# A change to a kernel

A Trainium2 kernel in raw Bass. Each change is traced through the code before it is run; then its result is given, and at the end why.

## The inputs

The reference program's inputs, by name, type and shape:

~~~text
L0_attn_x: float32 [8, 512, 256]
L0_attn_Wq: float32 [256, 256]
L0_attn_bq: float32 [256]
L0_attn_Wk: float32 [256, 256]
L0_attn_bk: float32 [256]
L0_attn_Wv: float32 [256, 256]
L0_attn_bv: float32 [256]
L0_ffn_gate_w: float32 [8, 256]
L0_ffn_gate_b: float32 [8]
L0_ffn_rms_w: float32 [8]
L0_ffn_w1: float32 [8, 256, 512]
L0_ffn_b1: float32 [8, 512]
L0_ffn_w2: float32 [8, 512, 256]
L0_ffn_b2: float32 [8, 256]
L1_attn_Wq: float32 [256, 16, 64]
L1_attn_Wkv_down: float32 [256, 64]
L1_attn_Wk_up: float32 [64, 16, 64]
L1_attn_Wv_up: float32 [64, 16, 64]
L1_attn_Wout: float32 [16, 64, 256]
L1_ffn_attention_mask: float32 [4, 1, 1024, 1024]
L1_ffn_position_ids: int32 [4, 1024]
L1_ffn_router_w: float32 [256, 1]
L1_ffn_router_b: float32 [1]
L1_ffn_wq: float32 [256, 256]
L1_ffn_wk: float32 [256, 256]
L1_ffn_wv: float32 [256, 256]
L1_ffn_wo: float32 [256, 256]
L1_ffn_w1: float32 [256, 1024]
L1_ffn_w2: float32 [1024, 256]
L1_ffn_ln1: float32 [256]
L1_ffn_ln2: float32 [256]
~~~

## The kernel

This version passes the check below. Parts that the changes do not touch are left out, as marked.

~~~python
from contextlib import ExitStack
import numpy as np
import concourse.bass as bass
from concourse import mybir
F32 = mybir.dt.float32
F16 = mybir.dt.float16
I32 = mybir.dt.int32
U32 = mybir.dt.uint32
ALU = mybir.AluOpType
ACT = mybir.ActivationFunctionType
AX = mybir.AxisListType
P = 128
BATCH, SEQ, D = 8, 512, 256
TILES = SEQ // P
KD = D // P
EXPERTS, EXPERT_HID = 8, 512
HID_TILES = EXPERTS * EXPERT_HID // P
# ... lines 18 to 24 left out
HEAD_STEPS = 106
# ... lines 26 to 29 left out
GATE_STEPS = 5 + RSQRT_STEPS + 8
STAGES = 2 * BATCH
# ... lines 32 to 51 left out
def layernorm_variance(dve, step, at, stats, col, var):
# ... lines 53 to 55 left out
    dve.tensor_tensor(gap, stats[:, :, 1], stats[:, :, 4], ALU.subtract).then_inc(step, 1)
# ... lines 57 to 66 left out
def layernorm_apply(dve, step, at, x4, y4, col, rstd):
    mean = col[:, 3, :]
    dve.wait_ge(step, at)
    for t in range(TILES):
        dve.tensor_scalar(y4[:, t, :], x4[:, t, :], mean[:, t:t + 1], rstd[:, t:t + 1],
                          ALU.subtract, ALU.mult).then_inc(step, 1)
def pool_variance(pool, step, at, stats, col, const, var, minus_half):
# ... lines 74 to 77 left out
    pool.tensor_tensor(gap, stats[:, :, 1], stats[:, :, 4], ALU.subtract).then_inc(step, 1)
# ... lines 79 to 105 left out
def split_matmul(pe, out, w_hi, w_lo, v_hi, v_lo, first, final):
    pe.matmul(out, w_hi, v_hi, start=first, stop=False)
# ... lines 108 to 121 left out
KEY_COLS = sum(SEQ - t * P for t in range(TILES))
# ... lines 123 to 125 left out
class LatentSources:
    def __init__(self, nc, stack, program, io):
        def sb(name, shape, dt=F32):
            return stack.enter_context(nc.sbuf_tensor(f"latent_{name}", shape, dt, side="right"))
        def sem(name):
            return program.enter_context(nc.semaphore(f"latent_{name}"))
# ... lines 132 to 147 left out
class RouterEarly:
# ... lines 149 to 151 left out
    def __init__(self, nc, stack):
        def sb(name, shape):
            return stack.enter_context(nc.sbuf_tensor(f"router_{name}", shape, F32))
# ... lines 155 to 159 left out
        self.rstd = sb("rstd", [P, BATCH * TILES])
# ... lines 161 to 174 left out
    def weigh(self, dve, step, at, x, col, scratch, slots):
# ... lines 176 to 178 left out
        dve.scalar_tensor_tensor(scratch[:, col % slots, :], x[:, b, t, :], self.ln_col[:, 3, col:col + 1],
                                 self.router[:, :], ALU.subtract, ALU.mult,
                                 accum_out=self.w_col[:, b, t:t + 1]).then_inc(step, 1)
def expert_and_head_layers(nc, keep, x, ident, early, sources, io):
    with ExitStack() as ctx:
        def sb(name, shape, dt=F32):
            return ctx.enter_context(nc.sbuf_tensor(name, shape, dt))
        def sem(name):
            return keep.enter_context(nc.semaphore(name))
        w1_hi = sb("w1_hi", [P, KD, HID_TILES * P], F16)
        w1_lo = sb("w1_lo", [P, KD, HID_TILES * P], F16)
        w2_hi = sb("w2_hi", [P, HID_TILES, D], F16)
        w2_lo = sb("w2_lo", [P, HID_TILES, D], F16)
# ... lines 192 to 197 left out
        b1_col = sb("b1_col", [P, HID_TILES])
# ... lines 199 to 230 left out
        def split_chunk_head(act, c):
            act.wait_ge(slot_in[c % SLOTS], 16 * (c // SLOTS + 1))
            if c == V_CHUNK:
                for k in range(KD):
                    last = act.activation(by_dim(chunks[c][2], k), staged_values(k), ACT.Copy, scale=WS)
                last.then_inc(chunk_head, 1)
                return
            act.activation(chunks[c][2], staged(c), ACT.Copy, scale=WS).then_inc(chunk_head, 1)
        def split_chunk_tail(dve, c):
            dve.wait_ge(chunk_head, c + 1)
            if c == V_CHUNK:
                for k in range(KD):
                    last = dve.scalar_tensor_tensor(by_dim(chunks[c][3], k), staged_values(k), WS,
                                                    by_dim(chunks[c][2], k), ALU.mult, ALU.subtract)
                last.then_inc(chunk_tail, 1)
                return
            dve.scalar_tensor_tensor(chunks[c][3], staged(c), WS, chunks[c][2], ALU.mult,
                                     ALU.subtract).then_inc(chunk_tail, 1)
        def chunks_at(ht):
            if ht % (EXPERT_HID // P) != 0:
                return []
            e = ht // (EXPERT_HID // P) + 1
            return [2 * e, 2 * e + 1] if e < EXPERTS else list(range(2 * EXPERTS, len(chunks)))
        b1_rows = sb("b1_rows", [HID_TILES, P])
        gate_rows = sb("gate_rows", [EXPERTS, D])
        b2_rows = sb("b2_rows", [EXPERTS, D])
        ones = sb("ones", [EXPERTS, 1])
        gate_t = sb("gate_t", [P, KD, EXPERTS])
        small_in = keep.software(nc.semaphore("small_in"))
        small_t = sem("small_t")
        small_out = sem("small_out")
        ones_set = sem("ones_set")
        SMALL_LOADS = 9
        GBUF = 4
        AHEAD = 3
        GROUP = 4
        y = sb("y", [P, TILES, D])
        y_hi = sb("y_hi", [P, 2, KD, SEQ], F16)
# ... lines 269 to 274 stand in the diff
        acc_sb = sb("acc_sb", [P, KD, SEQ])
        stats = sb("stats", [P, TILES, 6])
        ln_col = sb("ln_col", [P, 4, TILES])
        var = sb("var", [P, TILES])
        rstd = sb("rstd", [P, TILES])
        newton = sb("newton", [P, TILES])
        shift = sb("shift", [P, TILES])
        logit_rows = sb("logit_rows", [EXPERTS, SEQ])
        logit = sb("logit", [P, TILES, EXPERTS])
        logit_sq = sb("logit_sq", [P, TILES, EXPERTS])
        gate_c = sb("gate_c", [P, 6, TILES])
        half_gain = sb("half_gain", [P, TILES])
        qk = sb("qk", [P, 2 * D])
        qk_rot = sb("qk_rot", [P, 2 * D])
        rot = sb("rot", [P, 4, D])
        v_rows = sb("v_rows", [P, TILES, D])
        prod = sb("prod", [P, GROUP * HEADS * HEAD_DIM])
        score = sb("score", [P, TILES * HEADS, HEADS])
        s_col = sb("s_col", [P, 3, TILES * HEADS])
        o_rows = sb("o_rows", [P, TILES, D])
        hid = ctx.enter_context(nc.psum_tensor("hid", [P, 4, SEQ], F32))
        acc = ctx.enter_context(nc.psum_tensor("acc", [P, KD, SEQ], F32))
        turn = ctx.enter_context(nc.psum_tensor("turn", [P, 2, 512], F32))
        turn_rows = turn[:, :, :].rearrange("p a (b d) -> p (a b) d", d=D)
        norm_step = sem("norm_step")
        normed = sem("normed")
        y_turned = sem("y_turned")
        y_split = sem("y_split")
        up_done = sem("up_done")
        gelu_done = sem("gelu_done")
# ... lines 305 to 314 left out
        z_split = sem("z_split")
# ... lines 316 to 322 left out
        SECOND_PASS = [STAGES - 1 - BATCH_OF[::-1].index(b) for b in range(BATCH)]
# ... lines 324 to 327 left out
        PREP_AT = 22
        NEXT_AT = PREP_AT + 5
        LAG = AHEAD
# ... lines 331 to 335 left out
        SUM_PIECE = [SHIFT_PIECE[1] + 1, SHIFT_PIECE[1] + 2 + GROUPS * HALF]
        VALUE_PIECE = [SHIFT_PIECE[1] + 2 + GROUPS * t + t // HALF for t in range(TILES)]
        PIECES = VALUE_PIECE[-1] + GROUPS + 1
        QKV_HT = (*range(7, NEXT_AT), NEXT_AT + 3)
        Z_HT = range(2, PREP_AT - 6)
        ROWS_COST, SCORE_COST = 1.5, 1.06
        z_slot, qkv_slot, piece_slot = [], [], []
        clock = 0.0
        for b in range(BATCH):
            ready = (FIRST_PASS[b] + 1) * HID_TILES + Z_HT[0]
            at = max(ready, int(clock) - 7)
            if b > 0:
                while at > max(ready, qkv_slot[-1][-1] + 2) and at % HID_TILES not in Z_HT:
                    at -= 1
            while at % HID_TILES not in Z_HT or (b > 0 and at <= qkv_slot[-1][-1] + 1):
                at += 1
            z_slot.append(at)
            clock = max(clock, at + 7.0)
            tiles, slots = [], []
            for i in range(PIECES):
                if i in QKV_PIECE:
                    at = int(clock)
                    while at % HID_TILES not in QKV_HT:
                        at += 1
                    tiles.append(at)
                    clock = max(clock, at + 1.0)
                slots.append(int(clock))
                clock += ROWS_COST if i in QKV_PIECE else SCORE_COST
            qkv_slot.append(tiles)
            piece_slot.append(slots)
# ... lines 366 to 378 stand in the diff
                    pe.wait_ge(gelu_done, 2 * (n * HID_TILES + ht - 3))
                cols = slice(ht * P, (ht + 1) * P)
                for k in range(KD):
                    last = split_matmul(pe, hid[:, ht % 4, :], w1_hi[:, k, cols], w1_lo[:, k, cols],
                                        y_hi[:, odd, k, :], y_lo[:, odd, k, :], k == 0, k == KD - 1)
                last.then_inc(up_done, 1)
            def down(ht):
                if ht == 0 and not first:
                    pe.wait_ge(acc_out, 2 * n)
                pe.wait_ge(tail_done, n * HID_TILES + ht + 1)
                for k in range(KD):
                    cols = slice(k * P, (k + 1) * P)
                    last = split_matmul(pe, acc[:, k, :], w2_hi[:, ht, cols], w2_lo[:, ht, cols],
                                        g_hi[:, ht % GBUF, :], g_lo[:, ht % GBUF, :],
                                        ht == 0, ht == HID_TILES - 1)
                last.then_inc(down_done, 1)
            for ht in range(AHEAD):
                up(ht)
            for ht in range(HID_TILES):
                slot = n * HID_TILES + ht
                if ht + AHEAD < HID_TILES:
                    up(ht + AHEAD)
                down(ht)
                if ht == 0 and not first:
                    pe.wait_ge(*freed)
                    turn_acc(pe, n)
                    freed = (x_added, TILES * n)
                if ht == LOGIT_AT:
                    pe.wait_ge(*freed)
                    for k in range(KD):
                        last = split_matmul(pe, turn[0:EXPERTS, 0, :], gate_hi[:, k, :], gate_lo[:, k, :],
                                            y_hi[:, odd, k, :], y_lo[:, odd, k, :], k == 0, k == KD - 1)
                    last.then_inc(logit_done, 1)
                if ht == TURN_LOGIT_AT:
                    pe.wait_ge(gate_step, n * GATE_STEPS + 1)
                    for t in range(TILES):
                        last = pe.transpose(turn[:, 1, t * EXPERTS:(t + 1) * EXPERTS],
                                            logit_rows[:, t * P:(t + 1) * P], ident[0:EXPERTS, 0:EXPERTS])
                    last.then_inc(logit_turned, 1)
                    freed = (gate_step, n * GATE_STEPS + 2)
                for b in range(BATCH):
                    if slot == z_slot[b] + 4:
# ... lines 421 to 430 stand in the diff
                                for a, (zz, ww) in enumerate(((z_hi, wqkv_hi), (z_hi, wqkv_lo), (z_lo, wqkv_hi))):
                                    last = pe.matmul(out, zz[:, k, t * P:(t + 1) * P], ww[:, k, lo:hi],
                                                     start=(k == 0 and a == 0), stop=(k == KD - 1 and a == 2))
                        last.then_inc(qkv_done, 1)
                        freed = (head_step, HEAD_STEPS * b + tile_at(t) + 2)
                if ht == NEXT_AT and not last_stage:
# ... lines 437 to 443 stand in the diff
        def value_at(t):
            return 70 + 8 * t + 2 * (t // HALF)
        def turn_acc(pe, n):
            pe.wait_ge(acc_out, 2 * n)
            for t in range(TILES):
                for k in range(KD):
                    last = pe.transpose(turn_rows[:, t, k * P:(k + 1) * P],
                                        acc_sb[:, k, t * P:(t + 1) * P], ident[:, :])
            last.then_inc(acc_turned, 1)
        def copy_acc(act, n):
            act.wait_ge(down_done, n * HID_TILES)
            for k in range(KD):
                act.activation(acc_sb[:, k, :], acc[:, k, :], ACT.Identity, bias=b2_sum[:, k:k + 1],
                               scale=1.0 / WS).then_inc(acc_out, 1)
        def add_stage(dve, n, batch):
            dve.wait_ge(acc_turned, n)
            dve.wait_ge(gate_step, n * GATE_STEPS)
            for t in range(TILES):
                xt = x[:, batch, t, :]
                dve.scalar_tensor_tensor(xt, turn_rows[:, t, :], half_gain[:, t:t + 1], xt,
                                         ALU.mult, ALU.add).then_inc(x_added, 1)
        def gate_logits(act, n):
            act.wait_ge(logit_done, n + 1)
            act.activation(logit_rows[:, :], turn[0:EXPERTS, 0, :], ACT.Identity, bias=gate_bias[:, 0:1],
                           scale=1.0 / WS).then_inc(gate_step, 1)
        def gate_norm(dve, n, part):
            at = n * GATE_STEPS
            ms, r, t, mx = (gate_c[:, i, :] for i in (0, 1, 2, 3))
            wide = [P, TILES, EXPERTS]
# ... lines 473 to 475 left out
            dve.tensor_copy(logit[:, :, :], turn[:, 1, 0:TILES * EXPERTS].rearrange("p (t e) -> p t e", t=TILES)
# ... lines 477 to 484 left out
        def gate_shift(dve, at, r, mx, wide):
# ... lines 486 to 494 left out
            dve.tensor_tensor(logit[:, :, :], logit[:, :, :], mx.unsqueeze(2).to_broadcast(wide),
                              ALU.subtract).then_inc(gate_step, 1)
# ... lines 497 to 507 left out
        def split_turned(dve, hi, lo, turned, count, split, at):
            dve.wait_ge(turned, count)
            for k in range(KD):
                dve.tensor_copy(hi[:, k, :], turn[:, k, :]).then_inc(split, 1)
            dve.wait_ge(split, at + KD)
            for k in range(KD):
                dve.tensor_tensor(lo[:, k, :], turn[:, k, :], hi[:, k, :], ALU.subtract).then_inc(split, 1)
        def rows_qkv(dve, j, t):
            at = HEAD_STEPS * j + tile_at(t)
            dve.wait_ge(qkv_done, TILES * j + t + 1)
            dve.scalar_tensor_tensor(qk[:, :], turn[:, 0, :], 1.0 / WS, qkv_bias[:, 0:2 * D],
                                     ALU.mult, ALU.add).then_inc(head_step, 1)
            dve.scalar_tensor_tensor(v_rows[:, t, :].rearrange("p (d j) -> p d j", d=HEAD_DIM),
                                     turn[:, 1, 0:D].rearrange("p (d j) -> p d j", d=HEAD_DIM), 1.0 / WS,
# ... lines 522 to 533 left out
            dve.tensor_tensor(out[:, :, :, 0], r[0], r[1], ALU.subtract).then_inc(head_step, 1)
# ... lines 535 to 549 left out
        def score_shift(dve, j, i):
# ... lines 551 to 555 left out
            dve.tensor_tensor(score[:, rows, :], score[:, rows, :],
                              s_col[:, 0, rows].unsqueeze(2).to_broadcast([P, HALF * HEADS, HEADS]),
                              ALU.subtract).then_inc(head_step, 1)
        def score_sum(dve, j, i):
            at = HEAD_STEPS * j + value_at(HALF * i) - 2
            rows = half_rows(i)
            dve.wait_ge(head_exp, 2 * j + i + 1)
            dve.tensor_reduce(s_col[:, 1, rows], score[:, rows, :], AX.X, ALU.add).then_inc(head_step, 1)
            dve.wait_ge(head_step, at + 1)
            dve.reciprocal(s_col[:, 2, rows], s_col[:, 1, rows]).then_inc(head_step, 1)
        def rows_values(dve, j, t, g):
            at = HEAD_STEPS * j + value_at(t) + 2 * g
            wide = [P, GROUP, HEAD_DIM, HEADS]
            row = t * HEADS + g * GROUP
            e4 = score[:, row:row + GROUP, :].unsqueeze(2).to_broadcast(wide)
            v4 = v_rows[:, t, :].rearrange("p (d j) -> p d j", d=HEAD_DIM).unsqueeze(1).to_broadcast(wide)
            pr = prod[:, :].rearrange("p (i d j) -> p i d j", i=GROUP, d=HEAD_DIM)
            dve.wait_ge(head_step, at)
            dve.tensor_tensor(pr, e4, v4, ALU.mult).then_inc(head_step, 1)
            dve.wait_ge(head_step, at + 1)
            dve.tensor_reduce(o_rows[:, t, g * GROUP * HEAD_DIM:(g + 1) * GROUP * HEAD_DIM].rearrange(
                "p (i d) -> p i d", d=HEAD_DIM), pr, AX.X, ALU.add).then_inc(head_step, 1)
        def add_attention(dve, j):
            at = HEAD_STEPS * (j + 1) - 2
            heads = o_rows[:, :, :].rearrange("p t (i d) -> p (t i) d", d=HEAD_DIM)
            dve.wait_ge(head_step, at)
            dve.tensor_tensor(heads, heads, s_col[:, 2, :].unsqueeze(2).to_broadcast([P, TILES * HEADS, HEAD_DIM]),
                              ALU.mult).then_inc(head_step, 1)
            dve.wait_ge(head_step, at + 1)
            dve.tensor_tensor(x[:, j, :, :], x[:, j, :, :], o_rows[:, :, :], ALU.add).then_inc(head_step, 1)
        def normalise(dve, q, batch, part):
            at = LN_STEPS * q + TILES
            if part == 0:
                layernorm_stats(dve, norm_step, x[:, batch, :, :], stats)
            else:
                layernorm_columns(dve, norm_step, at, stats, ln_col, var[:, :], rstd[:, :], newton[:, :])
                dve.wait_ge(norm_step, LN_STEPS * (q + 1) - 1)
                dve.scalar_tensor_tensor(shift[:, :], ln_col[:, 3, :], -1.0, rstd[:, :], ALU.mult,
                                         ALU.mult).then_inc(norm_step, 1)
        def apply_norm(act, q, batch):
            act.wait_ge(norm_step, LN_STEPS * (q + 1))
            for t in range(TILES):
# ... lines 598 to 611 stand in the diff
                    rows_qkv(dve, j, t)
                elif QKV_PIECE[t] < i <= QKV_PIECE[t] + GROUPS:
                    rows_score(dve, j, t, i - QKV_PIECE[t] - 1)
                elif VALUE_PIECE[t] <= i < VALUE_PIECE[t] + GROUPS:
                    rows_values(dve, j, t, i - VALUE_PIECE[t])
            if i in SHIFT_PIECE:
                score_shift(dve, j, SHIFT_PIECE.index(i))
            elif i in SUM_PIECE:
                score_sum(dve, j, SUM_PIECE.index(i))
            elif i == PIECES - 1:
                add_attention(dve, j)
        EARLY_AT = 12
        EARLY_WEIGHTS_AT = EARLY_AT + early.BATCHES + 1
        def early_piece(dve, ht):
            if ht == EARLY_AT:
                dve.wait_ge(x_added, TILES * (STAGES - 1))
                dve.wait_ge(head_step, HEAD_STEPS * BATCH)
            if EARLY_AT <= ht < EARLY_AT + early.BATCHES:
                early.batch_stats(dve, early_step, x, ht - EARLY_AT)
            elif ht == EARLY_AT + early.BATCHES:
                early.columns(dve, early_step, early.STATS_AT, 0, early.COLS)
                dve.wait_ge(early_step, early.COLUMNS_AT)
                dve.wait_ge(router_in, 48)
                dve.tensor_copy(early.pos_rows_f[:, :], early.pos_rows[:, :])
            elif EARLY_WEIGHTS_AT <= ht < EARLY_WEIGHTS_AT + early.BATCHES:
                for t in range(TILES):
                    early.weigh(dve, early_step, early.COLUMNS_AT, x, TILES * (ht - EARLY_WEIGHTS_AT) + t, rot, 4)
        def dve_stage(dve, n):
            odd, first, last_stage = n % 2, n == 0, n == STAGES - 1
            if first:
                split_turned(dve, y_hi[:, 0, :, :], y_lo[:, 0, :, :], y_turned, 1, y_split, 0)
            for ht in range(HID_TILES):
                slot = n * HID_TILES + ht
                for c in chunks_at(ht) if first else ():
                    split_chunk_tail(dve, c)
                if ht == 1 and not first:
                    add_stage(dve, n, BATCH_OF[n - 1])
                if ht in GATE_AT:
                    gate_norm(dve, n, GATE_AT.index(ht))
                if ht == GAIN_AT:
                    gate_gain(dve, n)
                if last_stage:
                    early_piece(dve, ht)
                for b in range(BATCH):
                    if slot == z_slot[b]:
# ... lines 657 to 667 stand in the diff
                if not last_stage and ht == PREP_AT:
                    if first:
                        dve.wait_ge(x_rest, 16 * (BATCH - 1))
                    if n + 1 in SECOND_PASS:
# ... lines 672 to 682 stand in the diff
                copy_acc(act, n)
            for ht in range(HID_TILES):
                slot = n * HID_TILES + ht
                g = ht % GBUF
                act.wait_ge(up_done, n * HID_TILES + ht + 1)
                if not (first and ht < GBUF):
                    act.wait_ge(down_done, n * HID_TILES + ht - GBUF + 1)
                for out in (g_full, g_hi):
                    act.activation(out[:, g, :], hid[:, ht % 4, :], ACT.Gelu, bias=b1_col[:, ht:ht + 1],
                                   scale=1.0 / WS).then_inc(gelu_done, 1)
                for c in chunks_at(ht) if first else ():
                    split_chunk_head(act, c)
                due = slot - LAG
                if ht == LOGIT_AT + LAG:
                    gate_logits(act, n)
                if ht == GATE_AT[1] + LAG + 1:
                    act.wait_ge(gate_step, (n + 1) * GATE_STEPS - 4)
                    act.activation(logit[:, :, :], logit[:, :, :], ACT.Exp, scale=2.0).then_inc(gate_exp, 1)
                for b in range(BATCH):
                    if due == z_slot[b] + 3:
# ... lines 703 to 710 stand in the diff
                            act.activation(score[:, half_rows(i), :], score[:, half_rows(i), :], ACT.Exp,
                                           scale=float(HEAD_DIM) ** -0.5).then_inc(head_exp, 1)
                if ht == PREP_AT + LAG + 3 and not last_stage:
# ... lines 714 to 721 stand in the diff
            pool.dma_start(b1_rows[:, :], io["b1"].rearrange("e (j p) -> (e j) p", p=P)).then_inc(small_in, 16)
            pool.dma_start(gate_rows[:, :], io["gate_w"]).then_inc(small_in, 16)
            pool.dma_start(b2_rows[:, :], io["b2"]).then_inc(small_in, 16)
            pool.dma_start(gate_bias[:, :], io["gate_b"].rearrange("(e o) -> e o", o=1)).then_inc(small_in, 16)
            pool.dma_start(rms_w[:, :], io["rms_w"].partition_broadcast(P)).then_inc(small_in, 16)
            for i, name in enumerate(("bq", "bk", "bv")):
                pool.dma_start(qkv_bias[:, i * D:(i + 1) * D], io[name].partition_broadcast(P)).then_inc(small_in, 16)
            pool.dma_start(rope[:, :, :, :],
                           io["rope_tab"].rearrange("(t p) c i -> p t c i", p=P)).then_inc(small_in, 16)
        def small_turns(pe):
            pe.wait_ge(small_in, 16 * SMALL_LOADS)
            pe.wait_ge(ones_set, 1)
            pe.transpose(small[:, 0:HID_TILES], b1_rows[:, :], ident[0:HID_TILES, 0:HID_TILES])
            for k in range(KD):
                pe.matmul(small[:, 64 + k:65 + k], b2_rows[:, k * P:(k + 1) * P], ones[:, :], start=True, stop=True)
            for k in range(KD):
                last = pe.transpose(small[:, 128 + k * EXPERTS:128 + (k + 1) * EXPERTS],
                                    gate_rows[:, k * P:(k + 1) * P], ident[0:EXPERTS, 0:EXPERTS])
            last.then_inc(small_t, 1)
        def small_copies(dve):
            dve.wait_ge(small_t, 1)
            dve.tensor_copy(b1_col[:, :], small[:, 0:HID_TILES]).then_inc(small_out, 1)
            dve.tensor_copy(b2_sum[:, :], small[:, 64:64 + KD]).then_inc(small_out, 1)
            dve.tensor_scalar(gate_t[:, :, :], small[:, 128:128 + KD * EXPERTS].rearrange("p (k e) -> p k e", k=KD),
                              WS, None, ALU.mult).then_inc(small_out, 1)
            dve.wait_ge(small_out, 3)
            dve.tensor_copy(gate_hi[:, :, :], gate_t[:, :, :]).then_inc(small_out, 1)
            dve.wait_ge(small_out, 4)
            dve.tensor_tensor(gate_lo[:, :, :], gate_t[:, :, :], gate_hi[:, :, :], ALU.subtract).then_inc(small_out, 1)
        SMALL_STEPS = 5
        with nc.Block() as block:
            @block.tensor
            def _(pe):
                small_turns(pe)
# ... lines 756 to 762 stand in the diff
                    freed = pe_stage(pe, n, freed)
                turn_acc(pe, STAGES)
            @block.vector
            def _(dve):
                dve.wait_ge(x_first, 16)
                for part in range(LN_PARTS):
                    normalise(dve, 0, 0, part)
                small_copies(dve)
                for c in range(2):
                    split_chunk_tail(dve, c)
                for n in range(STAGES):
                    dve_stage(dve, n)
                add_stage(dve, STAGES, BATCH_OF[-1])
            @block.sync
            def _(sp):
                sp.dma_start(x[:, 0], io["x"][0].rearrange("(t p) d -> p t d", p=P)).then_inc(x_first, 16)
                for c in range(SLOTS):
                    load_chunk(sp, c)
                for c in range(SLOTS, len(chunks)):
                    if c == SLOTS + 2:
                        for b in range(1, BATCH):
                            sp.dma_start(x[:, b], io["x"][b].rearrange("(t p) d -> p t d", p=P)).then_inc(x_rest, 16)
                    load_chunk(sp, c)
                sp.dma_start(early.router[:, :], io["router_w"].rearrange("d o -> (d o)").partition_broadcast(P)).then_inc(router_in, 16)
                sp.dma_start(early.bias[:, :], io["router_b"].partition_broadcast(P)).then_inc(router_in, 16)
                sp.dma_start(early.pos_rows[:, :], io["position_ids"][:, 0:SEQ].rearrange("b (t p) -> b t p", p=P)
                             ).then_inc(router_in, 16)
                sp.wait_ge(chunk_tail, len(chunks))
                sources.load(sp)
            @block.gpsimd
            def _(pool):
                small_loads(pool)
                for n in range(STAGES):
                    pool_stage(pool, n)
            @block.scalar
            def _(act):
# ... lines 799 to 802 left out
                for n in range(STAGES):
                    act_stage(act, n)
                copy_acc(act, STAGES)
# ... lines 806 to 816 left out
class LatentWeights:
    def __init__(self, nc, stack):
        def sb(name, shape, dt=F32):
            return stack.enter_context(nc.sbuf_tensor(f"mla_{name}", shape, dt))
# ... lines 821 to 831 left out
class LatentFold:
    FIRST_BANK = 3
    def __init__(self, nc, stack, sem, ps, ident, sources, weights):
        def sb(name, shape, dt=F32):
            return stack.enter_context(nc.sbuf_tensor(f"fold_{name}", shape, dt))
# ... lines 837 to 856 left out
    def turn(self, pe):
        ps, first = self.ps, self.FIRST_BANK
        for i, (w, there) in enumerate(((self.wk, self.k_in), (self.wv, self.v_in))):
            pe.wait_ge(there, 16)
            for m in range(MLA_PAIRS):
                last = pe.transpose(ps[:, first + i, m * LATENT:(m + 1) * LATENT], w[:, m * P:(m + 1) * P],
# ... lines 863 to 865 left out
        for m in range(MLA_PAIRS):
            if m == 6:
                pe.wait_ge(self.turn_out, 2)
            bank = first + (2, 3, 4, 0)[m // 2]
# ... lines 870 to 888 left out
    def turned_copies(self, act):
        act.wait_ge(self.cleared, 2)
        for n, w in enumerate((self.wk_t, self.wv_t)):
            act.wait_ge(self.turned, n + 1)
            for i in range(2):
                rows = slice(i * MLA_DIM, (i + 1) * MLA_DIM)
                act.activation(w[rows, :, i, :], self.ps[rows, self.FIRST_BANK + n, :].rearrange("p (m c) -> p m c", c=LATENT),
                               ACT.Copy).then_inc(self.turn_out, 1)
        for n in range(4):
            act.wait_ge(self.turned, n + 3)
            act.activation(self.wq_t[:, 2 * n:2 * n + 2, :].rearrange("p m d -> p (m d)"),
                           self.ps[:, self.FIRST_BANK + (2, 3, 4, 0)[n], :], ACT.Copy).then_inc(self.turn_out, 1)
    def folded_copies(self, act, m):
# ... lines 902 to 904 left out
        act.activation(self.b_full[:, m % 2, :], self.ps[:, self.bank(m), D:2 * D], ACT.Copy, scale=WS)
        act.activation(self.a_full[:, m % 2, :, :, :].rearrange("p k i c -> p (k i c)"), self.ps[:, self.bank(m), 0:D],
                       ACT.Copy, scale=WS).then_inc(self.fold_out, 1)
# ... lines 908 to 910 left out
    def constants(self, pool):
# ... lines 912 to 936 left out
        for i in range(2):
            pool.tensor_tensor(to.down_lo[:, :, i, :], self.down[:, :, :], to.down_hi[:, :, i, :], ALU.subtract)
    def split(self, pool, m):
        to, slot = self.to, m % 2
# ... lines 941 to 945 left out
        pool.tensor_tensor(a_lo, self.a_full[:, slot, :, :, :], a_hi, ALU.subtract).then_inc(self.split_step, 1)
        pool.tensor_tensor(to.b_lo[:, m, :], self.b_full[:, slot, :], to.b_hi[:, m, :],
                           ALU.subtract).then_inc(self.split_step, 1)
def routed_layer(nc, keep, tag, x, ident, early, io, out=None, sources=None, latent=None):
    with ExitStack() as ctx:
        def sb(name, shape, dt=F32):
            return ctx.enter_context(nc.sbuf_tensor(f"{tag}_{name}", shape, dt))
        def sem(name):
            return keep.enter_context(nc.semaphore(f"{tag}_{name}"))
# ... lines 955 to 970 left out
        with ExitStack() as part:
            def tmp(name, shape, dt=F32):
                return part.enter_context(nc.sbuf_tensor(f"{tag}_{name}", shape, dt))
            def tsem(name):
                return keep.enter_context(nc.semaphore(f"{tag}_{name}"))
# ... lines 976 to 985 left out
            norm_step = tsem("norm_step")
            normed = tsem("normed")
# ... lines 988 to 999 left out
            with nc.Block() as block:
# ... lines 1001 to 1084 left out
                def _(pe):
                    pe.transpose(ps[:, 1, 0:16], early.pos_rows_f[:, :], ident[0:16, 0:16]).then_inc(cols_turned, 1)
                    if fold is not None:
                        fold.turn(pe)
# ... lines 1089 to 1202 left out
        def angles(dve):
# ... lines 1204 to 1210 left out
            for i, quarter in enumerate((0.0, 0.25)):
# ... lines 1212 to 1216 left out
                dve.tensor_scalar(k, k, ROUND, None, ALU.subtract).then_inc(ang_step, 1)
# ... lines 1218 to 1374 left out
        def rotate(dve, pr):
# ... lines 1376 to 1389 left out
            for a in range(2):
# ... lines 1391 to 1393 left out
                dve.tensor_tensor(out[:, :, :, 0:half], parts[0], parts[1], ALU.subtract).then_inc(rot_step, 1)
# ... lines 1395 to 1404 left out
        def softmax_shift(dve, pr):
# ... lines 1406 to 1419 left out
            dve.tensor_tensor(sv, sv, mx.unsqueeze(2).to_broadcast([P, HEADS, ROWS]), ALU.subtract).then_inc(s_step, 1)
# ... lines 1421 to 1435 left out
        with nc.Block() as block:
# ... lines 1437 to 1500 left out
            def _(dve):
# ... lines 1502 to 1537 left out
                def processed(pr):
# ... lines 1539 to 1547 left out
                    dve.tensor_tensor(proc_lo[:, pr, :], proc[:, pr, :], proc_hi[:, pr, :],
                                      ALU.subtract).then_inc(proc_step, 1)
# ... lines 1550 to 1588 left out
            def _(act):
                def h_copy():
                    act.wait_ge(h_turned, 1)
                    for k in range(KD):
                        act.activation(h_t[:, k, :], ps[:, 1 + k, :], ACT.Copy).then_inc(h_out, 1)
                def half_copy(a):
                    act.wait_ge(h_turned, 2 + a)
                    for k in range(KD):
                        act.activation(h_t[:, k, half_cols(a)], ps[:, H_BANK[a], half_cols(k)],
                                       ACT.Copy).then_inc(h_out, 1)
# ... lines 1599 to 1602 left out
                def hot_copy(pr):
                    act.wait_ge(hot_turned, pr + 1)
                    act.activation(slot_hot[:, pr, :, :].rearrange("p t n -> p (t n)"),
                                   ps[:, (7, 0)[pr % 2], :], ACT.Copy).then_inc(hot_out, 1)
                def value_blocks(pr):
                    act.wait_ge(v_done, 2 * (pr // 2 + 1))
                    for i in range(2):
                        own = ps[i * ROWS:(i + 1) * ROWS, V_BANK[pr], (pr % 2) * D:(pr % 2 + 1) * D].rearrange(
                            "p (m h d) -> p m h d", m=8, h=2)
                        for c in range(2):
                            act.activation(v_blk[c * ROWS:(c + 1) * ROWS, 2 * pr + i, :, c, :], own[:, :, c, :],
                                           ACT.Copy).then_inc(v_out, 1)
                def qk_copy(pr):
                    act.wait_ge(qk_turned, pr + 1)
                    for a in range(2):
                        act.activation(qk_t[:, pr, a * BLOCKS:(a + 1) * BLOCKS, :].rearrange("p m n -> p (m n)"),
                                       ps[:, TURN_BANK[pr][a], :], ACT.Copy).then_inc(qkt_out, 1)
# ... lines 1620 to 1622 left out
                def p_copy(pr):
                    act.wait_ge(p_turned, pr + 1)
                    for m in range(2):
                        act.activation(p_t[:, pr % 2, 4 * m:4 * m + 4, :].rearrange("p m n -> p (m n)"),
                                       ps[:, TURN_BANK[pr][m], :], ACT.Copy).then_inc(p_out, 1)
                def o_copy(pr):
                    act.wait_ge(o_turned, pr + 1)
                    act.activation(o_t[:, pr % 2, :, :].rearrange("p k n -> p (k n)"), ps[:, TURN_BANK[pr][1], 0:D],
                                   ACT.Copy).then_inc(ot_out, 1)
# ... lines 1632 to 1650 left out
def latent_attention_layer(nc, keep, x, ident, early, latent):
    with ExitStack() as ctx:
        def sb(name, shape, dt=F32):
            return ctx.enter_context(nc.sbuf_tensor(f"mla_{name}", shape, dt))
        def sem(name):
            return keep.enter_context(nc.semaphore(f"mla_{name}"))
# ... lines 1657 to 1667 left out
        y_hi = sb("y_hi", [P, 2, KD, SEQ], F16)
        y_lo = sb("y_lo", [P, 2, KD, SEQ], F16)
# ... lines 1670 to 1673 left out
        rstd = sb("rstd", [P, TILES])
# ... lines 1675 to 1693 left out
        norm_step = sem("norm_step")
        y_turned = sem("y_turned")
        y_split = sem("y_split")
# ... lines 1697 to 1762 left out
        def tensor_step(pe, b, slot, h):
# ... lines 1764 to 1815 left out
            if exists(after) and h in TURN_AT:
# ... lines 1817 to 1819 left out
                else:
                    pe.wait_ge(y_split, 2 * KD * after + 2 * k)
# ... lines 1822 to 1824 left out
            if exists(after) and h == LATENT_AT:
                pe.wait_ge(y_split, 2 * KD * (after + 1))
                for k in range(KD):
                    last = split_matmul(pe, ps[:, 6, :], down_hi[:, k, :, :].rearrange("p a c -> p (a c)"),
                                        down_lo[:, k, :, :].rearrange("p a c -> p (a c)"),
                                        y_hi[:, 1 - slot, k, :], y_lo[:, 1 - slot, k, :], k == 0, k == KD - 1)
# ... lines 1831 to 1860 left out
            if exists(hb) and h % 2 == 0:
                if not isinstance(hn, int) or hn > 0:
                    pe.wait_ge(q_copied, hn)
                if hh == 0:
                    pe.wait_ge(y_split, 2 * KD * (hb + 1))
                if exists(after) and h == TURN_AT[0] + 1:
                    pe.wait_ge(y_split, 2 * KD * after + 2)
# ... lines 1868 to 1873 left out
                for k in range(KD):
                    last = split_matmul(pe, ps[:, 6, :], a_hi[:, k, hh:hh + 2, :].rearrange("p a c -> p (a c)"),
                                        a_lo[:, k, hh:hh + 2, :].rearrange("p a c -> p (a c)"),
                                        y_hi[:, qslot, k, :], y_lo[:, qslot, k, :], k == 0, k == KD - 1)
# ... lines 1878 to 1918 left out
        def vector_step(dve, b, slot, h):
# ... lines 1920 to 1951 left out
            if exists(before) and h == INVERT_AT:
# ... lines 1953 to 1958 left out
                dve.scalar_tensor_tensor(inv_part[:, 1, :], inv[:, :], INV_SCALE, inv_part[:, 0, :],
                                         ALU.mult, ALU.subtract).then_inc(inv_step, 1)
            if exists(after) and h in TURN_AT:
                k = TURN_AT.index(h)
                dve.wait_ge(y_split, 2 * (KD * after + k) + 1)
                dve.tensor_tensor(y_lo[:, 1 - slot, k, :], ps[:, 6, :], y_hi[:, 1 - slot, k, :],
                                  ALU.subtract).then_inc(y_split, 1)
            if exists(after) and h == LATENT_AT:
# ... lines 1967 to 1973 left out
                dve.tensor_tensor(key_hl[tails, 1 - slot, :], lat[tails, :], key_hl[tails, 1 - slot, :],
                                  ALU.subtract).then_inc(lat_step, 1)
            if exists(after) and h == VALUE_AT:
# ... lines 1977 to 1980 left out
                dve.tensor_tensor(val_lo[:, 1 - slot, :, 0:LATENT], src, val_hi[:, 1 - slot, :, 0:LATENT],
                                  ALU.subtract).then_inc(val_out, 1)
# ... lines 1983 to 1987 left out
            if exists(hb):
                dve.wait_ge(exp_done, 2 * (hn + 1))
                dve.tensor_tensor(p_lo[:, hh % 2, :], p_full[:, hh % 2, :], p_hi[:, hh % 2, :],
                                  ALU.subtract).then_inc(p_tail, 1)
            if isinstance(b, int) and b >= BATCH - 1:
                early_piece(dve, (b - BATCH + 1) * H + h)
        def scalar_step(act, b, slot, h):
# ... lines 1995 to 2001 left out
            if exists(after) and h in TURN_AT:
                k = TURN_AT.index(h)
                act.wait_ge(y_turned, KD * after + k + 1)
                act.activation(y_hi[:, 1 - slot, k, :], ps[:, 6, :], ACT.Copy).then_inc(y_split, 1)
            if exists(before) and SPREAD_AT <= h < SPREAD_AT + MLA_PAIRS:
                m = h - SPREAD_AT
                act.wait_ge(scaled, MLA_PAIRS * before + m + 1)
                act.activation(o_hi[:, m, :], o[:, 1 - slot, m, :], ACT.Copy).then_inc(o_head, 1)
            if exists(b):
# ... lines 2011 to 2015 left out
                act.activation(sum_row[:, i, :], ps[LATENT:LATENT + 1, own_bank, :], ACT.Copy).then_inc(pv_out, 1)
                act.activation(o[rows, slot, h // 2, :], ps[0:LATENT, own_bank, :], ACT.Copy).then_inc(pv_out, 1)
            hb, hh, hn = head_of(b, h + LEAD)
            if exists(hb) and h % 2 == 0:
                act.wait_ge(q_done, hb * MLA_PAIRS + hh // 2 + 1)
                for i in range(2):
                    own = slice(i * LATENT, (i + 1) * LATENT)
                    act.activation(q_hi[own, (hh + i) % RING, :], ps[own, 6, :], ACT.Copy,
# ... lines 2024 to 2026 left out
                act.activation(q_full[:, hh // 2 % 2, :], ps[:, 6, :], ACT.Copy, scale=1.0 / WS).then_inc(q_copied, 2)
        def pool_step(pool, b, slot, h):
# ... lines 2029 to 2035 left out
            if exists(before) and SPREAD_AT <= h < SPREAD_AT + MLA_PAIRS:
                m = h - SPREAD_AT
                pool.wait_ge(o_head, MLA_PAIRS * before + m + 1)
                pool.tensor_tensor(o_lo[:, m, :], o[:, 1 - slot, m, :], o_hi[:, m, :], ALU.subtract).then_inc(o_tail, 1)
            hb, hh, hn = head_of(b, h + LEAD)
            if exists(hb) and h % 2 == 0:
                pool.wait_ge(q_copied, hn + 2)
                for i in range(2):
# ... lines 2044 to 2048 left out
                    pool.tensor_tensor(q_lo[0:LATENT, ring, :], q_full[own, hh // 2 % 2, :], q_hi[own, ring, :],
                                       ALU.subtract).then_inc(q_tail, 1)
# ... lines 2051 to 2160 left out
~~~

## The check

Each version is built for the chip and then run in the instruction-level simulator with its race detector on. The run must end, and the outputs must be finite and agree with the reference within bounds. A version can fail by a data race, a semaphore race, a deadlock, NaN or inf, wrong values, a read of memory that it has not written, or a refusal by the build. The simulator fills memory that was never written with NaN and refuses most reads of bytes that still belong to an earlier tile.

## Change 1, to the kernel above

~~~diff
--- before.py
+++ after.py
@@ -269,6 +269,7 @@
         y_lo = sb("y_lo", [P, 2, KD, SEQ], F16)
         z_hi = sb("z_hi", [P, KD, SEQ], F16)
         z_lo = sb("z_lo", [P, KD, SEQ], F16)
+        turn_full = sb("turn_full", [P, KD, SEQ])
         g_full = sb("g_full", [P, GBUF, SEQ])
         g_hi = sb("g_hi", [P, GBUF, SEQ], F16)
         g_lo = sb("g_lo", [P, GBUF, SEQ], F16)
@@ -366,13 +367,16 @@
             assert slots[-1] < (SECOND_PASS[b] - 1) * HID_TILES + PREP_AT, (b, slots[-1])
         norm_at = sorted([(z_slot[b], 0, b) for b in range(BATCH)]
                          + [(n * HID_TILES + PREP_AT, 1, n) for n in range(STAGES - 1)])
+        FIRST_SPLIT, SPLIT_STEPS, COPY_STEPS = 2 * KD, 3 * KD, 2 * KD
+        def y_split_at(n):
+            return FIRST_SPLIT + SPLIT_STEPS * n
         def norm_of(kind, which):
             return 1 + [(c, w) for _, c, w in norm_at].index((kind, which))
         def pe_stage(pe, n, freed):
             odd, first, last_stage = n % 2, n == 0, n == STAGES - 1
             def up(ht):
                 if ht == 0:
-                    pe.wait_ge(y_split, 4 * (n + 1))
+                    pe.wait_ge(y_split, y_split_at(n))
                 if first and ht % (EXPERT_HID // P) == 0:
                     pe.wait_ge(chunk_tail, 2 * (ht // (EXPERT_HID // P) + 1))
                 if not (first and ht < 4):
@@ -421,10 +425,10 @@
                         pe.wait_ge(normed, TILES * (norm_of(0, b) + 1))
                         pe.wait_ge(*freed)
                         transpose_tiles(pe, y, turn, ident[:, :]).then_inc(z_turned, 1)
-                        freed = (z_split, 4 * (b + 1))
+                        freed = (z_split, SPLIT_STEPS * b + COPY_STEPS)
                     if slot in qkv_slot[b]:
                         t = qkv_slot[b].index(slot)
-                        pe.wait_ge(z_split, 4 * (b + 1))
+                        pe.wait_ge(z_split, SPLIT_STEPS * (b + 1))
                         pe.wait_ge(*freed)
                         for lo, hi, out in ((0, 2 * D, turn[:, 0, :]), (2 * D, QKV, turn[:, 1, 0:D])):
                             for k in range(KD):
@@ -437,7 +441,7 @@
                     pe.wait_ge(normed, TILES * (norm_of(1, n) + 1))
                     pe.wait_ge(*freed)
                     transpose_tiles(pe, y, turn, ident[:, :]).then_inc(y_turned, 1)
-                    freed = (y_split, 4 * (n + 2))
+                    freed = (y_split, y_split_at(n) + COPY_STEPS)
             return freed
         def tile_at(t):
             return 16 * t + 2 * (t // HALF)
@@ -598,14 +602,26 @@
                 act.activation(y[:, t, :], x[:, batch, t, :], ACT.Identity, bias=shift[:, t:t + 1],
                                scale=rstd[:, t:t + 1]).then_inc(normed, 1)
         def pool_stage(pool, n):
-            first = n == 0
+            odd, first, last_stage = n % 2, n == 0, n == STAGES - 1
             for ht in range(HID_TILES):
                 g = ht % GBUF
+                due = n * HID_TILES + ht - LAG
                 pool.wait_ge(gelu_done, 2 * (n * HID_TILES + ht + 1))
                 if not (first and ht < GBUF):
                     pool.wait_ge(down_done, n * HID_TILES + ht - GBUF + 1)
                 pool.tensor_tensor(g_lo[:, g, :], g_full[:, g, :], g_hi[:, g, :],
                                    ALU.subtract).then_inc(tail_done, 1)
+                for b in range(BATCH):
+                    if due == z_slot[b] + 5:
+                        pool.wait_ge(z_split, SPLIT_STEPS * b + COPY_STEPS)
+                        for k in range(KD):
+                            pool.tensor_tensor(z_lo[:, k, :], turn_full[:, k, :], z_hi[:, k, :],
+                                               ALU.subtract).then_inc(z_split, 1)
+                if ht == NEXT_AT + LAG + 1 and not last_stage:
+                    pool.wait_ge(y_split, y_split_at(n) + COPY_STEPS)
+                    for k in range(KD):
+                        pool.tensor_tensor(y_lo[:, 1 - odd, k, :], turn_full[:, k, :], y_hi[:, 1 - odd, k, :],
+                                           ALU.subtract).then_inc(y_split, 1)
         def head_piece(dve, j, i):
             for t in range(TILES):
                 if i == QKV_PIECE[t]:
@@ -657,11 +673,6 @@
                         dve.wait_ge(x_added, TILES * (FIRST_PASS[b] + 1))
                     if z_slot[b] <= slot < z_slot[b] + LN_PARTS:
                         normalise(dve, norm_of(0, b), b, slot - z_slot[b])
-                    if slot == z_slot[b] + 6:
-                        dve.wait_ge(z_split, 4 * b + KD)
-                        for k in range(KD):
-                            dve.tensor_tensor(z_lo[:, k, :], turn[:, k, :], z_hi[:, k, :],
-                                              ALU.subtract).then_inc(z_split, 1)
                     for i in range(PIECES):
                         if slot == piece_slot[b][i]:
                             head_piece(dve, b, i)
@@ -672,11 +683,6 @@
                         dve.wait_ge(head_step, HEAD_STEPS * (BATCH_OF[n + 1] + 1))
                 if not last_stage and PREP_AT <= ht < PREP_AT + LN_PARTS:
                     normalise(dve, norm_of(1, n), BATCH_OF[n + 1], ht - PREP_AT)
-                if not last_stage and ht == NEXT_AT + 2:
-                    for k in range(KD):
-                        dve.wait_ge(y_split, 4 * (n + 1) + KD)
-                        dve.tensor_tensor(y_lo[:, 1 - odd, k, :], turn[:, k, :], y_hi[:, 1 - odd, k, :],
-                                          ALU.subtract).then_inc(y_split, 1)
         def act_stage(act, n):
             odd, first, last_stage = n % 2, n == 0, n == STAGES - 1
             if not first:
@@ -703,8 +709,10 @@
                         apply_norm(act, norm_of(0, b), b)
                     if due == z_slot[b] + 5:
                         act.wait_ge(z_turned, b + 1)
-                        for k in range(KD):
-                            act.activation(z_hi[:, k, :], turn[:, k, :], ACT.Copy).then_inc(z_split, 1)
+                        act.wait_ge(y_split, y_split_at(z_slot[b] // HID_TILES))
+                        for out in (z_hi, turn_full):
+                            for k in range(KD):
+                                act.activation(out[:, k, :], turn[:, k, :], ACT.Copy).then_inc(z_split, 1)
                     for i in range(2):
                         if due == piece_slot[b][SHIFT_PIECE[i]] + 3:
                             act.wait_ge(head_step, HEAD_STEPS * b + tile_at(HALF * (i + 1) - 1) + 18)
@@ -714,8 +722,11 @@
                     apply_norm(act, norm_of(1, n), BATCH_OF[n + 1])
                 if ht == NEXT_AT + LAG + 1 and not last_stage:
                     act.wait_ge(y_turned, n + 2)
+                    act.wait_ge(z_split, SPLIT_STEPS * sum(z_slot[b] + 6 <= n * HID_TILES + NEXT_AT for b in range(BATCH)))
                     for k in range(KD):
                         act.activation(y_hi[:, 1 - odd, k, :], turn[:, k, :], ACT.Copy).then_inc(y_split, 1)
+                    for k in range(KD):
+                        act.activation(turn_full[:, k, :], turn[:, k, :], ACT.Copy).then_inc(y_split, 1)
         small = acc[:, 0, :]
         def small_loads(pool):
             pool.memset(ones[:, :], 1.0).then_inc(ones_set, 1)
@@ -756,7 +767,7 @@
                 pe.wait_ge(normed, TILES)
                 transpose_tiles(pe, y, turn, ident[:, :]).then_inc(y_turned, 1)
                 pe.wait_ge(small_out, SMALL_STEPS)
-                freed = (y_split, 4)
+                freed = (y_split, FIRST_SPLIT)
                 for n in range(STAGES):
                     if n == 1:
                         pe.wait_ge(chunk_tail, len(chunks))
~~~

### Trace

1. The hunks, in order.
 - `turn_full` is added: [P, KD, SEQ] F32, 2·512·4 = 4096 bytes per partition.
 - Constants become FIRST_SPLIT 4, SPLIT_STEPS 6, COPY_STEPS 4; `up(0)` waits `y_split_at(n)` = 4+6n.
 - PE's `freed` and qkv waits on `z_split` become 6b+4 and 6(b+1); `freed` after the y transposes becomes `y_split` 8+6n.
 - `pool_stage` gains the `z_lo` and `y_lo` subtractions, reading `turn_full`.
 - `dve_stage` loses both tail blocks with their waits on `z_split` (slot `z_slot[b] + 6`) and `y_split` (`NEXT_AT + 2`).
 - `act_stage` copies `turn` to the hi buffers and to `turn_full`, with one cross wait each way.
 - The initial `freed` is `(y_split, 4)`.

2. Do the counts of `y_split` agree? `split_turned` gives 2·KD = 4, and `up(0)` of n=0 waits 4. In stage 0 ACT adds 4 (8), Pool waits 8 and adds 2 (10), and n=1 waits 10. For n=7 ACT goes from 46 to 50, Pool to 52, and n=8 waits 52. The last preparation, n=14, goes from 88 to 94, and n=15 waits 94. ACT cannot add the next four early, because `y_turned` n+3 follows PE's wait on `y_split_at(n+1)`. These counts hold.

3. Do those of `z_split` agree? For b=0 ACT takes it to 4 and Pool to 6; for b=3, 18 to 22 to 24; for b=7, 42 to 46 to 48. PE waits 6(b+1) before the qkv matmuls and transposes b+1 only afterwards, so no later increment can satisfy Pool's wait on 6b+4.

4. Is `turn_full` overwritten while Pool reads it? For z after y, ACT waits `y_split_at(z_slot[b] // HID_TILES)`, which includes Pool's last subtraction of the previous stage. For y after z, `Z_HT` is 2..15, so z+6 is at most 21, and the sum counts every z up to this stage. For z after z and y after y, the PE waits of steps 2 and 3 precede the transposes. ACT writes the buffer before Pool's counted wait, so the first read is initialised. This suspicion closes.

5. Can the moved work deadlock? HID_TILES is 32, LAG 3, NEXT_AT 27. ACT and Pool do z at slot z+8, which needs up(z+8), issued by PE at z+5, and down(z+4), issued before the z transposes. The qkv matmuls start at z+7 or later. The y copies sit at ht=31 and need up(31), issued at 28, and down(27), issued before the y transposes. PE's qkv at ht=30 can wait for them. No cycle appears.

6. Are the new operands legal? Pool reads `turn_full` and a F16 hi buffer and writes F16, all in SBUF; the PSUM reads stay on ACT. Pool's `g_lo`, `z_lo` and `y_lo` are disjoint and no Pool instruction reads what its Pool neighbour wrote. The space total cannot be formed, since staging and source allocations are left out; growth is 4 KiB.

7. What did the removed DVE waits order besides the tails? `apply_norm` on ACT reads `shift[:, t:t + 1]` and `rstd[:, t:t + 1]`, single buffers. `normalise` with part 1 rewrites `rstd`, `newton` and `shift` on DVE, and its printed body waits only on `norm_step`, DVE's own counter. Before the change DVE waited `z_split` at slot z+6, at most ht 21. That increment came from ACT after `apply_norm(0, b)`. It therefore stood before `normalise` at PREP_AT = 22. Does anything else give that order now?

8. From y to the next z: `add_stage` at ht=1 waits `acc_turned`, which follows `copy_acc` on ACT, after the previous stage's `apply_norm`. That direction closes. From z to y inside one stage, the candidate is `rows_qkv`, whose `qkv_done` descends from ACT's z copies. It serves only if it stands before part 1's write of `rstd`, at slot 23 of the stage.

9. The schedule by hand, with four groups of four heads as `value_at` implies, QKV pieces at 0, 5, 10, 15 and about 40 pieces; passes are taken to start with batches 0 and 1, as their exact list is left out. For b=0, ready = 34 and z = 34; the clock is 41 and the qkv tiles fall at 41, 47, 53. The fourth would be 59 (ht 27), not in `QKV_HT`, and moves to 62. Twenty-four further pieces of 1.06 bring the clock from 64.5 to about 89.9.

10. For b=1, `int(clock) - 7` is 82, ht 18, outside `Z_HT`; the loop lowers it to 79, ht 15. The clock stays 89.9, so the first qkv tile is at 89 and `rows_qkv(1, 0)` at piece slot 90. In the same stage `normalise(1, 2)` runs at 86 and 87. DVE thus rewrites `rstd` and `shift` at 87, three slots before the wait that could order it. An end near 88.9 instead gives z=79 and a first piece at 89, still late.

11. Do other DVE waits cover it? Pieces of b=0 in slots 80 to 87 are values, waiting on `head_step`, DVE's own. The last `score_sum`, near 79, waits `head_exp` from an ACT instruction near slot 74, before `apply_norm` of b=1 at about 85. `add_stage` at 65 is too early. The waits before PREP are `x_rest` in stage 0 and `head_step`.

12. The gate remains. `GATE_AT` is left out. `turn` is not protected by a new `freed` between `LOGIT_AT` and `TURN_LOGIT_AT`, so both must precede the z transposes at ht 6 and up. This points to an early gate: ACT's Exp at `GATE_AT[1] + LAG + 1` would have to reach about ht 21 to order ACT's reads at ht 21. Nothing printed suggests so late a gate.

13. Does pacing help? DVE waits on neither `gelu_done` nor `up_done`, and slots are program positions only. The Trainium skill's "Architecture — The Big Picture" says engines run in parallel and synchronise only through semaphores. DVE can write `rstd` and `shift` while ACT reads them for `apply_norm(0, 1)`.

14. Weighing: counts, `turn_full`, PSUM ownership and progress hold. The fault met first is the write-after-read on `shift` and `rstd` between ACT's z normalisation and DVE's next-stage one, left unordered once the DVE wait on `z_split` goes. A race detector should report it even if timing keeps the values right. The doubts are the unseen pass order and gate positions. The forecast is a data race.

Verdict before the run: it fails with a data race (chance of passing: 17 in 100).

### Result

The version failed with a data race.

~~~text
RaceCondition: Single-core race (core 0)
WRITE(rstd) without proper synchronization with prior op READ(rstd) which is Activation instruction #233, but this WRITE is only synchronized with Activation instructions through #212.
Prior Instruction I-13907 : ACT Activation wait:S[norm_step]>=115 out=[dt.float32@y_set:[[1024, 128], [1, 256]]] in=[dt.float32@x_set+1024:[[8192, 128], [1, 256]], dt.float32@shift_set:[[4, 128], [1, 1]], dt.float32@rstd_set:[[4, 128], [1, 1]], 0] func=ActivationFunctionType.Identity  update:S[normed]++1
Current Instruction I-8924 : DVE TensorScalarPtr wait:S[norm_step]>=126 out=[dt.int32@rstd_set:[[4, 128], [1, 4]]] in=[dt.int32@var_set:[[4, 128], [1, 4]], 1] op0=AluOpType.logical_shift_right reverse0=False op1=AluOpType.bypass reverse1=False apply_transpose=False is_tensor_scalar_addr=False is_scalar_tensor_tensor=False is_tensor_tensor_scan=False negate_second_output=False  update:S[norm_step]++1
~~~

## Trying a fix

Steps 7 and 10 found it: ACT's `rstd` read at `norm_step` 115, for `x_set+1024` (batch 1), is still open when DVE's write at 126 starts. The repair makes `normalise` wait on `normed` for every earlier application, which also covers `shift`.

~~~diff
--- before.py
+++ after.py
@@ -593,4 +593,6 @@
                 layernorm_stats(dve, norm_step, x[:, batch, :, :], stats)
             else:
+                if q > 0:
+                    dve.wait_ge(normed, TILES * q)
                 layernorm_columns(dve, norm_step, at, stats, ln_col, var[:, :], rstd[:, :], newton[:, :])
                 dve.wait_ge(norm_step, LN_STEPS * (q + 1) - 1)
~~~

`TILES * q` counts exactly the ACT applications 0 to q-1, so both `rstd` and `shift` are rewritten after their last reads. For batch 1, ACT applies near slot 85 and needs nothing from DVE at slot 87, so no cycle appears; a y application at ht 28 precedes every later z. The remaining risk is a second race hidden by the first, likely in left-out lines, or a deadlock there. Both look small. Chance of passing: 88 in 100.

The patched version passed the check.

The run confirms that the wait on `normed` orders ACT's reads of `rstd` and `shift` before DVE's rewrites; the patched version was not run on a chip. The patch cures the fault and keeps the tails on Pool. It gives up the overlap of DVE's column work with ACT's previous application. The single buffers forbid that overlap only from the first write of `rstd`, so the column steps before that write also wait, though ACT's `apply_norm` reads nothing that they write. The message shows that nothing orders the read and the write, not that the read was still open when the write started. The forecast's slot 85 for ACT follows from the printed `due == z_slot[b] + 3` and LAG 3 once z is 79; the 79 rests on left-out lines. No other place to mend shows.

## Why change 1 failed

A buffer that one engine reads may be rewritten by another only after a wait that descends from the last read. The rule comes from the message and from the skill's statement that engines synchronise only through semaphores. Before the change, DVE's wait for `4 * b + KD` on `z_split`, which ACT raised after `apply_norm`, protected these lines. A chip could normalise with the new `rstd` or `shift`; not run.

The trace in hindsight. Steps 7 to 10 decided it, and they hold: the removed `z_split` wait, then z at 79 and "`normalise(1, 2)` runs at 86 and 87", before `rows_qkv` at 90. The message agrees in batch, pass order and buffer. The hand schedule of steps 9 and 10 recounts correctly from its assumptions, but rested on left-out lines for the QKV pieces, piece count and pass order. Step 11's places for `score_sum` and its ACT partner rest on the same, and step 12 guessed at `GATE_AT`. The result settles both doubts: no `head_exp`, gate or other wait orders this pair. The race on `shift`, named beside `rstd`, is likely but not what the message reports; the patched version orders both.

To carry over. When work moves from one engine to another, list every wait that leaves with it and check which single buffers elsewhere, here `rstd` and `shift`, were protected from overwriting only by that wait.
